# First-layer transposes of the quantised activations: the later row blocks move from the tensor engine to transposing DMAs, with deeper h_i buffering and a reshuffled scalar and vector schedule

A Trainium2 kernel in raw Bass, reviewed for correctness before it was run.

## The reference

~~~python
import numpy as np
import jax
import jax.numpy as jnp
def _softmax(x, axis=-1):
    return jax.nn.softmax(x, axis=axis)
def _gelu(x):
    return jax.nn.gelu(x, approximate=True)
def _silu(x):
    return jax.nn.silu(x)
def _sigmoid(x):
    return jax.nn.sigmoid(x)
def _layernorm(x, axis=-1, eps=1e-05):
    m = jnp.mean(x, axis=axis, keepdims=True)
    v = jnp.var(x, axis=axis, keepdims=True)
    return (x - m) / jnp.sqrt(v + eps)
def _scatter_add(tgt, idx, src, axis=0):
    return tgt.at[idx].add(src)
def _segment_sum(src, seg, n):
    return jax.ops.segment_sum(src, seg, n)
kernel_name = 'mk_adj_preln_d2_adj_r2_83f32d'
def setup_inputs(seed: int=0):
    np.random.seed(seed)
    _w = jnp.asarray
    def _rec_inputs():
        import jax
        import jax.numpy as jnp
        _gk = jax.random.key(seed)
        x = 0.5 + 0.2887 * jax.random.normal(jax.random.fold_in(_gk, 1), (2048, 512), jnp.float32)
        _a = jax.random.bernoulli(jax.random.fold_in(_gk, 2), 0.000976562, (2048, 2048))
        _a = jnp.logical_or(_a, jnp.eye(2048, dtype=bool))
        _af = _a.astype(jnp.float32)
        _af = _af * jax.random.uniform(jax.random.fold_in(_gk, 3), (2048, 2048), jnp.float32, 0.05, 1)
        adj = _af
        return (x, adj)
    x, adj = _rec_inputs()
    def _L0_gnn_setup():
        import jax, jax.numpy as jnp
        import numpy as np
        NBITS = 4
        N_NODES = 4096
        IN_F = 512
        OUT_F = 512
        def _act_quant(x, alpha, b):
            n = float(2 ** b - 1)
            xd = x / alpha
            xc = jnp.minimum(xd, 1.0)
            xq = jnp.round(xc * n) / n
            return xq * alpha
        def _weight_quant(w, alpha, b):
            n = float(2 ** b - 1)
            wd = w / alpha
            wc = jnp.clip(wd, -1.0, 1.0)
            wq = jnp.round(jnp.abs(wc) * n) / n * jnp.sign(wc)
            return wq * alpha
        key = jax.random.key(seed)
        k1, k2, k3 = jax.random.split(key, 3)
        stdv = 1.0 / np.sqrt(OUT_F)
        inp = {'input': jax.random.uniform(k1, (N_NODES, IN_F), dtype=jnp.float32), 'adj': jax.random.uniform(k2, (N_NODES, N_NODES), dtype=jnp.float32), 'adj_scaling_factor': jnp.float32(2.0), 'weight': jax.random.uniform(k3, (IN_F, OUT_F), minval=-stdv, maxval=stdv, dtype=jnp.float32), 'wgt_alpha': jnp.float32(3.0), 'act_alpha': jnp.float32(1.0), 'act_alpha2': jnp.float32(1.0)}
        return inp
    _L0_gnn_all = _L0_gnn_setup()
    _L0_gnn_in = {k: v for k, v in _L0_gnn_all.items() if k in ('adj_scaling_factor', 'weight', 'wgt_alpha', 'act_alpha', 'act_alpha2')}
    del _L0_gnn_all
    def _L1_gnn_setup():
        import jax, jax.numpy as jnp
        import numpy as np
        N, H, E, HEADS = (1500, 512, 10000, 8)
        DK = H // HEADS
        key = jax.random.key(seed)
        k1, k2, k3, k4 = jax.random.split(key, 4)
        inst_feature = jax.random.normal(k1, (N, H), dtype=jnp.float32)
        rel_pair_index = jax.random.randint(k2, (E, 2), 0, N, dtype=jnp.int64)
        agg = jnp.zeros((N, N), dtype=jnp.float32)
        agg = agg.at[rel_pair_index[:, 0], rel_pair_index[:, 1]].set(1.0)
        agg = agg.at[jnp.arange(N), jnp.arange(N)].set(1.0)
        std = float(np.sqrt(2.0 / (H + DK)))
        Wq = jax.random.normal(k3, (H, H), dtype=jnp.float32) * std
        Wk = jax.random.normal(k4, (H, H), dtype=jnp.float32) * std
        bq = jnp.zeros((H,), dtype=jnp.float32)
        bk = jnp.zeros((H,), dtype=jnp.float32)
        return {'inst_feature': inst_feature, 'aggregator_matrix': agg, 'rel_pair_index': rel_pair_index, 'Wq': Wq, 'bq': bq, 'Wk': Wk, 'bk': bk}
    _L1_gnn_all = _L1_gnn_setup()
    _L1_gnn_in = {k: v for k, v in _L1_gnn_all.items() if k in ('rel_pair_index', 'Wq', 'bq', 'Wk', 'bk')}
    del _L1_gnn_all
    return {'x': x, 'adj': adj, 'L0_gnn_adj_scaling_factor': _L0_gnn_in['adj_scaling_factor'], 'L0_gnn_weight': _L0_gnn_in['weight'], 'L0_gnn_wgt_alpha': _L0_gnn_in['wgt_alpha'], 'L0_gnn_act_alpha': _L0_gnn_in['act_alpha'], 'L0_gnn_act_alpha2': _L0_gnn_in['act_alpha2'], 'L1_gnn_rel_pair_index': _L1_gnn_in['rel_pair_index'], 'L1_gnn_Wq': _L1_gnn_in['Wq'], 'L1_gnn_bq': _L1_gnn_in['bq'], 'L1_gnn_Wk': _L1_gnn_in['Wk'], 'L1_gnn_bk': _L1_gnn_in['bk']}
def reference(x, adj, L0_gnn_adj_scaling_factor, L0_gnn_weight, L0_gnn_wgt_alpha, L0_gnn_act_alpha, L0_gnn_act_alpha2, L1_gnn_rel_pair_index, L1_gnn_Wq, L1_gnn_bq, L1_gnn_Wk, L1_gnn_bk):
    import jax
    import jax.numpy as jnp
    def _L0_gnn_ref(input, adj, adj_scaling_factor, weight, wgt_alpha, act_alpha, act_alpha2):
        import jax, jax.numpy as jnp
        import numpy as np
        NBITS = 4
        N_NODES = 4096
        IN_F = 512
        OUT_F = 512
        def _act_quant(x, alpha, b):
            n = float(2 ** b - 1)
            xd = x / alpha
            xc = jnp.minimum(xd, 1.0)
            xq = jnp.round(xc * n) / n
            return xq * alpha
        def _weight_quant(w, alpha, b):
            n = float(2 ** b - 1)
            wd = w / alpha
            wc = jnp.clip(wd, -1.0, 1.0)
            wq = jnp.round(jnp.abs(wc) * n) / n * jnp.sign(wc)
            return wq * alpha
        bit = NBITS
        wb = bit - 1
        mean = jax.lax.stop_gradient(jnp.mean(weight))
        std = jax.lax.stop_gradient(jnp.std(weight, ddof=1))
        w_norm = (weight - mean) / std
        weight_q = _weight_quant(w_norm, wgt_alpha, wb)
        x = _act_quant(input, act_alpha, bit)
        wgt_delta = wgt_alpha / (2 ** (bit - 1) - 1)
        act_delta = act_alpha / (2 ** bit - 1)
        support = jnp.matmul(x / act_delta, weight_q / wgt_delta)
        support = support * act_delta * wgt_delta
        support = jax.nn.relu(support)
        support_q = _act_quant(support, act_alpha2, bit)
        support_delta = act_alpha2 / (2 ** bit - 1)
        output = jnp.matmul(adj / adj_scaling_factor, support_q / support_delta)
        return output * adj_scaling_factor * support_delta
    def _L1_gnn_ref(inst_feature, aggregator_matrix, rel_pair_index, Wq, bq, Wk, bk):
        import jax, jax.numpy as jnp
        import numpy as np
        N, H, E, HEADS = (1500, 512, 10000, 8)
        DK = H // HEADS
        n = inst_feature.shape[0]
        sub = rel_pair_index[:, 0]
        obj = rel_pair_index[:, 1]
        q = (inst_feature[sub] @ Wq.T + bq).reshape(-1, HEADS, DK)
        k = (inst_feature[obj] @ Wk.T + bk).reshape(-1, HEADS, DK)
        att = ((q * k).sum(-1) / np.sqrt(DK)).T.astype(inst_feature.dtype)
        scores = jnp.zeros((HEADS, n, n), dtype=inst_feature.dtype)
        scores = scores.at[:, sub, obj].set(att)
        mask = (1.0 - aggregator_matrix).astype(bool)
        scores = jnp.where(mask[None], -jnp.inf, scores)
        di = jnp.arange(n)
        scores = scores.at[:, di, di].set(1e-07)
        attn = jax.nn.softmax(scores, axis=2)
        aggregator_factor = attn.sum(axis=0) / HEADS
        return aggregator_factor @ inst_feature
    h = jnp.maximum(_layernorm(x, axis=-1), 0.0)
    x = x + _L0_gnn_ref(h, adj, L0_gnn_adj_scaling_factor, L0_gnn_weight, L0_gnn_wgt_alpha, L0_gnn_act_alpha, L0_gnn_act_alpha2)
    h = jnp.maximum(_layernorm(x, axis=-1), 0.0)
    x = x + _L1_gnn_ref(h, adj, L1_gnn_rel_pair_index, L1_gnn_Wq, L1_gnn_bq, L1_gnn_Wk, L1_gnn_bk)
    return x
_drawn_inputs = setup_inputs
def setup_inputs(seed=0):
    import zlib
    import numpy as np
    out = dict(_drawn_inputs(seed))
    spreads = {'L1_gnn_bq': (0.0, 0.1), 'L1_gnn_bk': (0.0, 0.1)}
    factors = {}
    for name, (base, spread) in spreads.items():
        noise = np.random.default_rng([zlib.crc32(name.encode()), seed]).standard_normal(out[name].shape)
        drawn = base * np.exp(spread * noise) if base else spread * noise
        out[name] = jnp.asarray(drawn.astype(out[name].dtype))
    for name, factor in factors.items():
        out[name] = (out[name] * factor).astype(out[name].dtype)
    return out
~~~

## The kernel before

This version passed the check below.

Parts that the change does not touch are left out, as marked.

~~~python
from contextlib import ExitStack
import concourse.bass as bass
from concourse import mybir
ALU = mybir.AluOpType
ACT = mybir.ActivationFunctionType
AX_X = mybir.AxisListType.X
F32 = mybir.dt.float32
F32R = mybir.dt.float32r
BF16 = mybir.dt.bfloat16
U8 = mybir.dt.uint8
I16 = mybir.dt.int16
I32 = mybir.dt.int32
P = 128
EPS = 1e-5
ACT_LEVELS = 15.0
WGT_LEVELS = 7.0
BELOW_ONE = 1.0 - 2.0**-24
S_SCALE, S_WA, S_AA, S_AA2 = range(4)
C_RSC, C_RWA, C_RAA, C_RAA2, C_QIN, C_SUP0, C_SUP, C_OUT0, C_OUT, C_W = range(10)
W_MEAN, W_D, W_SQ, W_VAR, W_INV, W_ROOT, W_SCALE, W_BIAS = range(8)
def gnn_kernel(nc, x, adj, adj_t, weight, scalars, pairs, wq_t, bq, wk_t, bk, is_pair, out):
    N, D = x.shape
    T = N // P
    KD = D // P
    GT = 4
    G = T // GT
    CHUNK = T * P
    PIECE = CHUNK // 4
    NE = pairs.shape[0]
    EP = next(p for p in range(P, 0, -1) if NE % p == 0)
    EC = NE // EP
    HEADS = 8
    DK = D // HEADS
    LAG = 2
    WARM_SUMS, WARM_FIRST, WARM_T, WARM_S = 14, 14, (12, 4), (0, 12)
    RAW = 7
    PARTS = 3
    RING = 4
    ctx = ExitStack()
    with ctx:
        def sb(name, shape, dt):
            return ctx.enter_context(nc.sbuf_tensor(name, shape, dt))
        def ps(name, shape, dt):
            return ctx.enter_context(nc.psum_tensor(name, shape, dt))
        def align(at):
            return (at + 31) // 32 * 32
        def over(name, shape, dt, at):
            return nc.alloc_sbuf_tensor_at(name, shape, dt, offset=at)
        def sem(name):
            return ctx.enter_context(nc.semaphore(name))
        x_sb = sb("x_sb", [P, T, D], F32)
        sup_at = align(nc.sbuf_base)
        sup = sb("sup", [P, T, D], F32R)
        raw_at = align(nc.sbuf_base)
        raw = sb("raw", [P, RAW, CHUNK], F32)
        parts_at = align(nc.sbuf_base)
        hi = sb("hi", [P, PARTS, CHUNK], F32R)
        lo = sb("lo", [P, PARTS, CHUNK], F32R)
        w_sb = sb("w_sb", [P, KD, D], F32)
        w_i_at = align(nc.sbuf_base)
        w_i = sb("w_i", [P, KD, D], I16)
        w_q = sb("w_q", [P, KD, D], BF16)
        ring = sb("ring", [P, RING, D], F32)
        h_i = sb("h_i", [P, 2, D], I16)
        h_qT = sb("h_qT", [P, 2, D], BF16)
        z_sup = sb("z_sup", [P, 2, D], I16)
        junk = sb("junk", [P, CHUNK], U8)
        ident = sb("ident", [P, P], BF16)
        ones = sb("ones", [P, P], F32)
        sc = sb("sc", [P, 4], F32)
        cn = sb("cn", [P, 10], F32)
        below = sb("below", [P, 1], F32)
        screen = sb("screen", [P, T], F32)
        ones_row = sb("ones_row", [P, 2], F32)
        flag = sb("flag", [P, 1], I32)
        w_st = sb("w_st", [P, KD, 6], F32)
        w_half = sb("w_half", [P, 2], F32)
        w_mv = sb("w_mv", [P, 2], F32)
        w_sm = sb("w_sm", [P, 8], F32)
        x0s = sb("x0s", [P, 2], F32)
        st = sb("st", [P, T + 1, 6], F32)
        mv = sb("mv", [P, T, 2], F32)
        ve = sb("ve", [P, T], F32)
        rv = sb("rv", [P, T], F32)
        rs = sb("rs", [P, T], F32)
        nt = sb("nt", [P, T], F32)
        nm = sb("nm", [P, T], F32)
        row = 4 * N
        kT = over("kT", [P, KD, N], F32, sup_at)
        qT = over("qT", [P, KD, N], F32, parts_at)
        wqT_sb = over("wqT_sb", [P, KD, D], F32, parts_at + 4 * row)
        wkT_sb = over("wkT_sb", [P, KD, D], F32, parts_at + 5 * row)
        on_diag = over("on_diag", [P, N], F32, parts_at + 4 * row)
        attn_T = over("attn_T", [P, N], F32, parts_at + 5 * row)
# ... lines 95 to 97 left out
        ident32 = sb("ident32", [P, P], F32)
        bias_q = sb("bias_q", [P, KD], F32)
        bias_k = sb("bias_k", [P, KD], F32)
        pair_sb = over("pair_sb", [P, EC, 2], I32, parts_at)
        pair_at = over("pair_at", [P, EC], I32, parts_at + row)
        row_id = sb("row_id", [P, 1], F32)
        soft = sb("soft", [P, 4], F32)
        h_stage, q_stage, hT_stage, out_stage = (ring[:, b, :] for b in range(RING))
        acc = [ps(f"acc{b}", [P, D], F32) for b in range(8)]
        ps_S = [acc[6], acc[7]]
        psT = [acc[4][:, :].bitcast(BF16)[:, 0:D], acc[5][:, :].bitcast(BF16)[:, 0:D]]
        psT_i = [acc[4][:, :].bitcast(I16)[:, 0:D], acc[5][:, :].bitcast(I16)[:, 0:D]]
        first_ln = [(0, 1), (1, 1)] + [(t, 2) for t in range(2, T, 2)]
        second_ln = [(0, GT)] + [(t, 1) for t in range(GT, T)]
        FIRST = len(first_ln)
        x_loads = [(0, 1), (1, 1), (2, 2)] + [(g * GT, GT) for g in range(1, G)]
        x_in = [sem(f"x_in{n}") for n in range(len(x_loads))]
        w_in = [sem(f"w_in{k}") for k in range(KD)]
        sc_in = sem("sc_in")
        adj_in = [sem(f"adj_in{b}") for b in range(RAW)]
# ... lines 118 to 123 left out
        w_var = sem("w_var")
        w_sd = sem("w_sd")
        w_scale = sem("w_scale")
        w_bias = sem("w_bias")
        w_rounded = sem("w_rounded")
        wq_ready = sem("wq_ready")
        consts_ready = sem("consts_ready")
        x0_summed = sem("x0_summed")
        x0_squared = sem("x0_squared")
        x0_var = sem("x0_var")
        var_ready = sem("var_ready")
        nm_ready = sem("nm_ready")
        inverse_ready = sem("inverse_ready")
        root_ready = sem("root_ready")
        r_ready = sem("r_ready")
        relu_ready = sem("relu_ready")
        hq_ready = sem("hq_ready")
        hqT_in_psum = sem("hqT_in_psum")
        hqT_ready = sem("hqT_ready")
        sup_in_psum = sem("sup_in_psum")
        z_ready = sem("z_ready")
        sup_ready = sem("sup_ready")
        hi_piece = sem("hi_piece")
        lo_piece = sem("lo_piece")
        hi_ready = sem("hi_ready")
        lo_ready = sem("lo_ready")
        screened = sem("screened")
        chunk_used = sem("chunk_used")
        acc_done = sem("acc_done")
        x1_ready = sem("x1_ready")
        yp_ready = sem("yp_ready")
        out_ready = sem("out_ready")
        last_out_ready = sem("last_out_ready")
        out_stored = [sem(f"out_stored{b}") for b in range(RING)]
        row_counted = sem("row_counted")
        flag_sum = sem("flag_sum")
        flag_ready = sem("flag_ready")
# ... lines 161 to 190 left out
        def wait_hi(eng, k):
            if k <= GT:
                eng.wait_ge(hi_piece, 4 * (k + 1))
            else:
                eng.wait_ge(hi_ready, k - GT)
        def wait_lo(eng, k):
            if k <= GT:
                eng.wait_ge(lo_piece, 4 * (k + 1))
            else:
                eng.wait_ge(lo_ready, k - GT)
        def wait_part_free(eng, k):
            if PARTS <= k < PARTS + GT - 1:
                eng.wait_ge(chunk_used, k - PARTS + 1)
            elif k >= PARTS:
                eng.wait_ge(acc_done, k - PARTS + 1)
        halves = [slice(0, D // 2), slice(D // 2, D)]
        last_halves = [(acc[(T - 1) % 8], halves[0]), (acc[(T - 3) % 8], halves[1])]
        def first_no(t):
            return next(n + 1 for n, (a, m) in enumerate(first_ln) if a <= t < a + m)
        def second_no(t):
            return FIRST + next(n + 1 for n, (a, m) in enumerate(second_ln) if a <= t < a + m)
# ... lines 212 to 215 left out
        def one_ahead(eng, *sems):
            for s, step in sems:
                eng.sem_inc(s, step)
        @block.sync
        def _(sp):
# ... lines 221 to 231 left out
            def store(t):
                for n, cols in enumerate([slice(0, D)] if t < T - 1 else halves):
                    if t < T - 1:
                        sp.wait_ge(out_ready, t + 1)
                    else:
                        sp.wait_ge(last_out_ready, n + 1)
                    sp.dma_start(out[t * P:(t + 1) * P, cols], ring[:, t % RING, cols]).then_inc(out_stored[t % RING], 16)
            load_x(0)
            for k in range(KD):
                load_w(k)
            load_x(1)
            load_x(2)
            load_adj(0)
            load_x(3)
            load_adj(1)
            load_x(4)
            load_adj(2)
            load_x(5)
            for k in range(3, RAW):
                load_adj(k)
            nxt = RAW
            for s in range(GT, T):
                upto = min(T, RAW + 2 * (s - GT + 1))
                while nxt < upto:
                    load_adj(nxt)
                    nxt += 1
                for t in (range(GT) if s == GT else [s - 1]):
                    store(t)
            sp.wait_ge(flag_ready, 1)
            found = sp.value_load(flag[0:1, 0:1])
            store(T - 1)
            for b in range(RING):
                sp.wait_ge(out_stored[b], 16 * (T // RING + (b == (T - 1) % RING)))
            with sp.If(found > 0):
                one_ahead(sp, (g_out_stored, 16))
                sp.sem_inc(first_stored, 1)
                sp.dma_start(wqT_sb[:, :, :], wq_t.rearrange("(k p) o -> p k o", p=P)).then_inc(g_weights_in, 16)
                sp.dma_start(wkT_sb[:, :, :], wk_t.rearrange("(k p) o -> p k o", p=P)).then_inc(g_weights_in, 16)
                sp.dma_start(bias_q[:, :], bq).then_inc(g_weights_in, 16)
# ... lines 271 to 284 left out
        def _(act):
            def split_piece(p):
# ... lines 287 to 290 left out
                cols = slice(q * PIECE, (q + 1) * PIECE)
                nc.scalar.activation(hi[:, k % PARTS, cols], raw[:, k % RAW, cols], ACT.Copy).then_inc(hi_piece, 1)
            def split_hi(k):
                act.wait_ge(adj_in[k % RAW], 16 * (k // RAW + 1))
                wait_part_free(act, k)
                nc.scalar.activation(hi[:, k % PARTS, :], raw[:, k % RAW, :], ACT.Copy).then_inc(hi_ready, 1)
            def root(n, a, m):
                act.wait_ge(inverse_ready, n)
                nc.scalar.activation(rs[:, a:a + m], rv[:, a:a + m], ACT.Sqrt).then_inc(root_ready, 1)
            def screen_ones(k):
                act.wait_ge(adj_in[k % RAW], 16 * (k // RAW + 1))
                if k:
                    act.wait_ge(screened, k)
                nc.scalar.activation(junk[:, :], raw[:, k % RAW, :], ACT.Relu, bias=below[:, :],
                                     accum_out=screen[:, k:k + 1]).then_inc(screened, 1)
            def relu1(j):
                act.wait_ge(nm_ready, first_no(j))
                if j >= RING:
                    act.wait_ge(hq_ready, j - RING + 1)
                nc.scalar.activation(ring[:, j % RING, :], x_sb[:, j, :], ACT.Relu,
                                     bias=nm[:, j:j + 1]).then_inc(relu_ready, 1)
            def copy_T(j):
                act.wait_ge(hqT_in_psum, j + 1)
                if j >= 2:
                    act.wait_ge(sup_in_psum, j - 1)
                nc.scalar.activation(h_qT[:, j % 2, :], psT_i[j % 2], ACT.Copy).then_inc(hqT_ready, 1)
            def relu_sup(j):
                act.wait_ge(sup_in_psum, j + 1)
                if j >= 2:
                    act.wait_ge(sup_ready, j - 1)
                nc.scalar.activation(z_sup[:, j % 2, :], ps_S[j % 2][:, :], ACT.Relu,
                                     scale=cn[:, C_SUP:C_SUP + 1]).then_inc(z_ready, 1)
            def relu2(t):
                act.wait_ge(nm_ready, second_no(t))
                if t >= RING:
                    act.wait_ge(out_stored[t % RING], 16 * (t // RING))
                nc.scalar.activation(ring[:, t % RING, :], x_sb[:, t, :], ACT.Relu,
                                     bias=nm[:, t:t + 1]).then_inc(yp_ready, 1)
            def round_w(k):
                nc.scalar.activation(w_i[:, k, :], w_sb[:, k, :], ACT.Identity, bias=ws(W_BIAS),
                                     scale=ws(W_SCALE)).then_inc(w_rounded, 1)
            act.dma_start(sc[:, :], scalars.partition_broadcast(P)).then_inc(sc_in, 16)
            act.wait_ge(x_in[0], 16)
            nc.scalar.activation(junk[:, 0:D], x_sb[:, 0, :], ACT.Copy, accum_out=x0s[:, 0:1]).then_inc(x0_summed, 1)
            act.wait_ge(nm_ready, 1)
            nc.scalar.activation(junk[:, 0:D], x_sb[:, 0, :], ACT.Square, bias=nm[:, 0:1],
                                 accum_out=x0s[:, 1:2]).then_inc(x0_squared, 1)
            relu1(0)
            root(1, *first_ln[0])
            act.wait_ge(w_var, 1)
            W = D * D
            nc.scalar.activation(ws(W_ROOT), ws(W_INV), ACT.Sqrt, scale=-(W - 1.0) / W).then_inc(w_sd, 1)
            root(2, *first_ln[1])
            relu1(1)
            act.wait_ge(w_bias, 1)
            round_w(2)
            for j in range(T + LAG):
                if j < T:
                    copy_T(j)
                if j == 0:
                    round_w(3)
                if j % 2 == 0 and j + 2 < T:
                    n = first_no(j + 2)
                    root(n, *first_ln[n - 1])
                if j + 2 < T:
                    relu1(j + 2)
                if 1 <= j <= T:
                    relu_sup(j - 1)
                if j < T - 2:
                    split_piece(j)
                elif j <= T:
                    split_piece(2 * j - T + 2)
                    split_piece(2 * j - T + 3)
                if j == T + 1:
                    split_hi(GT + 1)
            act.wait_ge(const_ready, 3)
            seen = 0
            for s in range(GT, T):
                a, m = second_ln[s - GT]
                if s + 2 < T:
                    split_hi(s + 2)
                upto = min(s + 3, T, 2 * (s - GT + 1))
                if seen < upto:
                    screen_ones(seen)
                    seen += 1
                root(FIRST + 1 + s - GT, a, m)
                for t in range(a, a + m):
                    relu2(t)
# ... lines 379 to 381 left out
            assert seen == T
            root(FIRST + len(second_ln), T - 1, 1)
            with general(act):
                one_ahead(act, (g_qk_ready, 1))
                act.wait_ge(first_stored, 1)
                act.wait_ge(g_weights_in, 64)
                with act.Fori(0, T) as t:
                    act.wait_ge(g_projected, t + 2)
                    for o in range(KD):
                        nc.scalar.activation(qT[:, o, bass.ds(t * P, P)], acc[1][:, o * P:(o + 1) * P], ACT.Identity,
                                             bias=bias_q[:, o:o + 1])
# ... lines 393 to 395 left out
                with act.Fori(0, T) as t:
# ... lines 397 to 401 left out
                    act.wait_ge(g_out_in_psum, t + 1)
                    for b in range(KD):
                        ins = nc.scalar.activation(attn_T[:, b * D:(b + 1) * D], acc[b][:, :], ACT.Copy)
                    ins.then_inc(g_attnT_ready, 1)
        @block.gpsimd
        def _(pool):
            nc.gpsimd.memset(ident[:, :], 0.0).then_inc(ident_zero, 1)
            nc.gpsimd.memset(ones[:, :], 1.0).then_inc(const_ready, 1)
            pool.wait_ge(ident_zero, 1)
            nc.gpsimd.affine_select(out=ident[:, :], in_=ident[:, :], compare_op=ALU.not_equal, fill=1.0,
                                    base=0, pattern=[[-1, P]], channel_multiplier=1).then_inc(const_ready, 1)
            nc.gpsimd.memset(below[:, :], -BELOW_ONE).then_inc(const_ready, 1)
# ... lines 414 to 421 left out
            def refine(n, a, m, layer):
                r, v, q = rs[:, a:a + m], ve[:, a:a + m], nt[:, a:a + m]
                pool.wait_ge(root_ready, n)
                chain(nc.gpsimd.tensor_tensor(q, r, r, ALU.mult))
# ... lines 426 to 465 left out
        STEPS = 8 + 4 * HEADS - 1
        MASKED = 3e38
        DIAGONAL = 1e-7
        def general_vector(dve):
# ... lines 470 to 489 left out
            with dve.Fori(0, T) as t:
# ... lines 491 to 508 left out
                for h in range(HEADS):
                    dve.wait_ge(g_scores, t * HEADS + (h + 2))
                    for b in range(KD):
                        ins = nc.vector.scalar_tensor_tensor(raw[:, 2, b * D:(b + 1) * D], acc[4 * (h % 2) + b][:, :],
                                                             DK**-0.5, raw[:, 0, b * D:(b + 1) * D], ALU.mult, ALU.mult)
# ... lines 514 to 520 left out
                    if h == 0:
                        ins = nc.vector.tensor_scalar(attn, raw[:, 2, :], soft[:, 3:4], None, ALU.mult)
                    else:
                        ins = nc.vector.scalar_tensor_tensor(attn, raw[:, 2, :], soft[:, 3:4], attn, ALU.mult, ALU.add)
                    if h < HEADS - 1:
# ... lines 526 to 533 left out
        def _(dve):
            done = [0]
            def step(ins):
                done[0] += 1
                ins.then_inc(dve_chain, 1)
                return done[0]
            def chain(ins):
                dve.wait_ge(dve_chain, step(ins))
            def cc(i):
                return cn[:, i:i + 1]
            def scs(i):
                return sc[:, i:i + 1]
            def constants():
                dve.wait_ge(sc_in, 16)
                chain(nc.vector.reciprocal(cn[:, C_RSC:C_RAA2 + 1], sc[:, :]))
                nc.vector.tensor_scalar(cc(C_QIN), cc(C_RAA), ACT_LEVELS, None, ALU.mult)
                nc.vector.tensor_scalar(cc(C_W), cc(C_RWA), WGT_LEVELS, None, ALU.mult)
                nc.vector.scalar_tensor_tensor(cc(C_SUP0), scs(S_AA), 1.0 / WGT_LEVELS, scs(S_WA), ALU.mult, ALU.mult)
                chain(nc.vector.tensor_tensor(cc(C_OUT0), cc(C_RSC), scs(S_SCALE), ALU.mult))
                nc.vector.tensor_tensor(cc(C_SUP), cc(C_SUP0), cc(C_RAA2), ALU.mult)
                nc.vector.scalar_tensor_tensor(cc(C_OUT), cc(C_OUT0), 1.0 / ACT_LEVELS, scs(S_AA2), ALU.mult,
                                               ALU.mult).then_inc(consts_ready, 1)
            def wait_x(t):
                for n, (a, m) in enumerate(x_loads):
                    if a == t:
                        dve.wait_ge(x_in[n], 16)
            def stats(t):
                return nc.vector.bn_stats(st[:, t, :], x_sb[:, t, :])
            def mean_var(after, a, m):
                dve.wait_ge(dve_chain, after)
                for t in range(a, a + m):
                    ins = nc.vector.bn_aggr(mv[:, t, :], st[:, t, :])
                return step(ins)
            def variance(after, a, m):
                dve.wait_ge(dve_chain, after)
                nc.vector.tensor_scalar(ve[:, a:a + m], mv[:, a:a + m, 1], EPS, None, ALU.add).then_inc(var_ready, 1)
            def inverse(n, a, m):
                dve.wait_ge(var_ready, n - 1)
                nc.vector.reciprocal(rv[:, a:a + m], ve[:, a:a + m]).then_inc(inverse_ready, 1)
            def quantise_h(j):
                dve.wait_ge(relu_ready, j + 1)
                dve.wait_ge(r_ready, first_no(j))
                if j >= 2:
                    dve.wait_ge(hqT_in_psum, j - 1)
                nc.vector.tensor_scalar(h_i[:, j % 2, :], ring[:, j % RING, :], rs[:, j:j + 1], ACT_LEVELS, ALU.mult,
                                        ALU.min).then_inc(hq_ready, 1)
            def quantise_sup(i):
                dve.wait_ge(z_ready, i + 1)
                nc.vector.tensor_scalar(sup[:, i, :], z_sup[:, i % 2, :], ACT_LEVELS, None, ALU.min).then_inc(sup_ready, 1)
            def lo_of_piece(p):
                k, q = p // 4, p % 4
                dve.wait_ge(hi_piece, p + 1)
                cols = slice(q * PIECE, (q + 1) * PIECE)
                nc.vector.tensor_tensor(lo[:, k % PARTS, cols], raw[:, k % RAW, cols],
                                        hi[:, k % PARTS, cols].bitcast(F32), ALU.subtract).then_inc(lo_piece, 1)
            def split_lo(k):
                wait_hi(dve, k)
                nc.vector.tensor_tensor(lo[:, k % PARTS, :], raw[:, k % RAW, :], hi[:, k % PARTS, :].bitcast(F32),
                                        ALU.subtract).then_inc(lo_ready, 1)
            def result(t):
                dve.wait_ge(yp_ready, t + 1)
                dve.wait_ge(r_ready, second_no(t))
                nc.vector.scalar_tensor_tensor(ring[:, t % RING, :], ring[:, t % RING, :], rs[:, t:t + 1], x_sb[:, t, :],
                                               ALU.mult, ALU.add).then_inc(out_ready, 1)
            def last_result(t):
                n = FIRST + len(second_ln)
                r, v, q = (z[:, t:t + 1] for z in (rs, ve, nt))
                dve.wait_ge(out_stored[t % RING], 16 * (t // RING))
                relu_at = step(nc.vector.tensor_scalar(ring[:, t % RING, :], x_sb[:, t, :], mv[:, t, 0:1], 0.0,
                                                       ALU.subtract, ALU.max))
                dve.wait_ge(root_ready, n)
# ... lines 605 to 608 left out
                for cols in halves:
                    nc.vector.scalar_tensor_tensor(ring[:, t % RING, cols], ring[:, t % RING, cols], r, x_sb[:, t, cols],
                                                   ALU.mult, ALU.add).then_inc(last_out_ready, 1)
            def w_stats(k):
# ... lines 613 to 624 left out
            chain(w_stats(1))
            nc.vector.bn_aggr(w_half[:, :], w_st[:, 0:KD // 2, :].rearrange("p k s -> p (k s)")).then_inc(w_sum, 1)
            w_stats(2)
            dve.wait_ge(x0_var, 1)
            nc.vector.reciprocal(rv[:, 0:1], ve[:, 0:1]).then_inc(inverse_ready, 1)
            after = step(w_stats(3))
            dve.wait_ge(w_tot, 1)
            nc.vector.tensor_scalar(ws(W_MEAN), ps_S[0][:, 0:1], 1.0 / P, None, ALU.mult)
# ... lines 633 to 637 left out
            wait_x(1)
            stats_at = step(stats(1))
            dve.wait_ge(w_tot, 2)
            chain(nc.vector.tensor_scalar(w_sm[:, W_D:W_SQ + 1], ps_S[1][:, 0:2], 1.0 / P, None, ALU.mult))
            chain(nc.vector.scalar_tensor_tensor(ws(W_VAR), ws(W_D), ws(W_D), ws(W_SQ), ALU.mult, ALU.subtract))
            nc.vector.reciprocal(ws(W_INV), ws(W_VAR)).then_inc(w_var, 1)
            W = D * D
            nc.vector.tensor_tensor(ws(W_MEAN), ws(W_MEAN), ws(W_D), ALU.add)
            nc.vector.tensor_scalar(ws(W_VAR), ws(W_VAR), -W / (W - 1.0), None, ALU.mult)
            variance(mean_var(stats_at, *first_ln[1]), *first_ln[1])
            quantise_h(0)
            dve.wait_ge(w_sd, 1)
            chain(nc.vector.tensor_tensor(ws(W_D), ws(W_ROOT), ws(W_ROOT), ALU.mult))
            nc.vector.tensor_tensor(ws(W_SQ), ws(W_ROOT), cc(C_W), ALU.mult)
            chain(nc.vector.scalar_tensor_tensor(ws(W_D), ws(W_D), -0.5, ws(W_VAR), ALU.mult, ALU.mult))
            nc.vector.scalar_tensor_tensor(ws(W_SCALE), ws(W_D), 1.5, ws(W_SQ), ALU.add, ALU.mult).then_inc(w_scale, 1)
            inverse(2, *first_ln[1])
            dve.wait_ge(w_scale, 1)
            nc.vector.scalar_tensor_tensor(ws(W_BIAS), ws(W_SCALE), -1.0, ws(W_MEAN), ALU.mult, ALU.mult).then_inc(w_bias, 1)
            rounded = [round_w(k) for k in range(KD // 2)]
            for k in range(KD // 2):
                dve.wait_ge(dve_chain, rounded[k])
                clip_w(k)
            wait_x(2)
            stats(2)
            after = step(stats(3))
            for k in range(KD // 2, KD):
                dve.wait_ge(w_rounded, k - KD // 2 + 1)
                clip_w(k)
            variance(mean_var(after, *first_ln[2]), *first_ln[2])
            inverse(3, *first_ln[2])
            nxt = 4
            for j in range(T + 2):
                if j + 1 < T:
                    quantise_h(j + 1)
                if 1 <= j <= T:
                    lo_of_piece(j - 1)
                if nxt < T:
                    wait_x(nxt)
                    ins = stats(nxt)
                    if nxt % 2:
                        n = first_no(nxt)
                        variance(mean_var(step(ins), *first_ln[n - 1]), *first_ln[n - 1])
                        inverse(n, *first_ln[n - 1])
                    nxt += 1
                if 1 <= j <= T:
                    quantise_sup(j - 1)
                if j == T:
                    lo_of_piece(T)
                    lo_of_piece(T + 1)
                if j == T + 1:
                    lo_of_piece(T + 2)
                    lo_of_piece(T + 3)
                    split_lo(GT + 1)
            for s in range(GT, T + 1):
                a, m = second_ln[s - GT]
                sources = ([(t, acc[t % 8], slice(0, D)) for t in range(a, a + m)] if s < T else
                           [(a, bank, cols) for bank, cols in last_halves])
                for n, (t, bank, cols) in enumerate(sources):
                    dve.wait_ge(acc_done, a + n + 1)
                    nc.vector.scalar_tensor_tensor(x_sb[:, t, cols], bank[:, cols], cc(C_OUT), x_sb[:, t, cols],
                                                   ALU.mult, ALU.add).then_inc(x1_ready, 1)
                    if s == T:
                        dve.wait_ge(x1_ready, a + n + 1)
                        ins = nc.vector.bn_stats(st[:, a + n, :], x_sb[:, t, cols])
                if s < T:
                    for t in range(a, a + m):
                        dve.wait_ge(x1_ready, t + 1)
                        ins = stats(t)
                    after = mean_var(step(ins), a, m)
                else:
                    dve.wait_ge(dve_chain, step(ins))
                    after = step(nc.vector.bn_aggr(mv[:, a, :], st[:, a:a + 2, :].rearrange("p h s -> p (h s)")))
                variance(after, a, m)
                inverse(FIRST + 1 + s - GT, a, m)
                if s == T:
                    last_result(a)
# ... lines 715 to 718 left out
                    result(t)
                if s + 2 == T:
                    dve.wait_ge(screened, T)
                    chain(nc.vector.reduce_sum(ones_row[:, 0:1], screen[:, 0:T], AX_X))
                    nc.vector.tensor_scalar(ones_row[:, 1:2], ones_row[:, 0:1], 0.0, None, ALU.is_gt).then_inc(row_counted, 1)
                if s + 1 == T:
                    dve.wait_ge(flag_sum, 1)
                    nc.vector.tensor_copy(flag[:, :], acc[0][:, 0:1]).then_inc(flag_ready, 1)
            with general(dve):
                general_vector(dve)
        @block.tensor
        def _(pe):
            def transposes(j):
                pe.wait_ge(hq_ready, j + 1)
                if j >= 2:
                    pe.wait_ge(hqT_ready, j - 1)
                for k in range(KD):
                    ins = nc.tensor.transpose(psT[j % 2][:, k * P:(k + 1) * P],
                                              h_i[:, j % 2, k * P:(k + 1) * P].bitcast(BF16), ident[:, :])
                ins.then_inc(hqT_in_psum, 1)
            def support(j):
                pe.wait_ge(hqT_ready, j + 1)
                if j == 0:
                    pe.wait_ge(w_var, 1)
                if j >= 2:
                    pe.wait_ge(z_ready, j - 1)
                for k in range(KD):
                    if j == 0:
                        pe.wait_ge(wq_ready, k + 1)
                    ins = nc.tensor.matmul(ps_S[j % 2][:, :], h_qT[:, j % 2, k * P:(k + 1) * P], w_q[:, k, :],
                                           start=(k == 0), stop=(k == KD - 1))
                ins.then_inc(sup_in_psum, 1)
            def part(ring_of, slot, at):
                return ring_of[:, slot, at * P:(at + 1) * P]
            def aggregate_first(j):
                k = j // GT
                pe.wait_ge(sup_ready, j + 1)
                pe.wait_ge(hi_piece, j + 1)
                pe.wait_ge(lo_piece, j + 1)
                for t in range(GT):
# ... lines 759 to 761 left out
                    if j == T - 1:
                        ins.then_inc(acc_done, 1)
                if j % GT == GT - 1 and j < T - 1:
                    ins.then_inc(chunk_used, 1)
            def aggregate(t):
# ... lines 767 to 769 left out
                if t >= 8:
                    pe.wait_ge(x1_ready, t - 8 + 1)
                for bank, cols in [(acc[t % 8], slice(0, D))] if t < T - 1 else last_halves:
                    if t == T - 1 and cols is halves[1]:
                        pe.wait_ge(x1_ready, T - 2)
                    for j in range(T):
                        nc.tensor.matmul(bank[:, cols], part(hi, k % PARTS, j), sup[:, j, cols],
                                         start=(j == 0), stop=False)
                        ins = nc.tensor.matmul(bank[:, cols], part(lo, k % PARTS, j), sup[:, j, cols],
                                               start=False, stop=(j == T - 1))
                    ins.then_inc(acc_done, 1)
            pe.wait_ge(const_ready, 2)
            def warm_up(count):
                for _ in range(count):
                    nc.tensor.matmul(acc[0][:, 0:P], ident[:, :], ident[:, :], start=True, stop=True)
            pe.wait_ge(w_sum, 1)
            nc.tensor.matmul(ps_S[0][:, 0:1], ones[:, :], w_half[:, 0:1], start=True, stop=True).then_inc(w_tot, 1)
            warm_up(WARM_SUMS)
            pe.wait_ge(w_sum, 2)
            nc.tensor.matmul(ps_S[1][:, 0:2], ones[:, :], w_mv[:, :], start=True, stop=True).then_inc(w_tot, 1)
            warm_up(WARM_FIRST)
            for j in range(T + LAG):
                if j < T:
                    transposes(j)
                if j < LAG:
                    warm_up(WARM_T[j])
                if 1 <= j <= T:
                    support(j - 1)
                if j < LAG:
                    warm_up(WARM_S[j])
                if j >= LAG:
                    aggregate_first(j - LAG)
            for t in range(GT, T):
                if t == T - 1:
                    pe.wait_ge(row_counted, 1)
                    pe.wait_ge(x1_ready, 9)
                    nc.tensor.matmul(acc[0][:, 0:1], ones[:, :], ones_row[:, 1:2], start=True, stop=True).then_inc(flag_sum, 1)
                aggregate(t)
            with general(pe):
                one_ahead(pe, (g_projected, 1), (g_scores, 1), (g_attnT_in_psum, 1), (g_out_in_psum, 1))
                pe.wait_ge(first_stored, 1)
# ... lines 811 to 813 left out
                with pe.Fori(0, T) as t:
                    pe.wait_ge(g_h_staged, t + 1)
                    pe.wait_ge(g_hT_ready, t + 1)
                    for k in range(KD):
                        ins = nc.tensor.transpose(acc[0][:, k * P:(k + 1) * P], h_stage[:, k * P:(k + 1) * P], ident32[:, :])
                    ins.then_inc(g_hT_in_psum, 1)
                    pe.wait_ge(g_hT_ready, t + 2)
                    pe.wait_ge(g_qk_ready, t + 1)
                    for bank, w in ((acc[1], wqT_sb), (acc[2], wkT_sb)):
                        for o in range(KD):
                            for k in range(KD):
                                ins = nc.tensor.matmul(bank[:, o * P:(o + 1) * P], w[:, k, o * P:(o + 1) * P],
                                                       hT_stage[:, k * P:(k + 1) * P], start=(k == 0), stop=(k == KD - 1))
                    ins.then_inc(g_projected, 1)
                pe.wait_ge(g_qk_ready, T + 1)
                with pe.Fori(0, T) as t:
                    pe.wait_ge(g_q_staged, t + 1)
                    pe.wait_ge(g_out_ready, t + 1)
                    for h in range(HEADS):
                        if h >= 2:
                            pe.wait_ge(g_scores_read, t * HEADS + (h - 1))
                        lane = slice(DK * (h % 2), DK * (h % 2) + DK)
                        for b in range(KD):
                            ins = nc.tensor.matmul(acc[4 * (h % 2) + b][:, :], q_stage[lane, (h // 2) * P:(h // 2 + 1) * P],
                                                   kT[lane, h // 2, b * D:(b + 1) * D], start=True, stop=True)
# ... lines 839 to 849 left out
def kernel(x, adj, L0_gnn_adj_scaling_factor, L0_gnn_weight, L0_gnn_wgt_alpha, L0_gnn_act_alpha, L0_gnn_act_alpha2,
# ... lines 851 to 855 left out
    N, D = x.shape
    T, GT = N // P, 4
# ... lines 858 to 874 left out
    args = [nc.dram_tensor(n, a.shape, mybir.dt.from_np(a.dtype), kind="ExternalInput").ap() for n, a in arrays.items()]
    out = nc.dram_tensor("out", x.shape, F32, kind="ExternalOutput").ap()
    is_pair = nc.dram_tensor("is_pair", (N, N), F32, kind="Internal").ap()
# ... lines 878 to 881 left out
~~~

## The change

The first eight row blocks of quantised activations are still transposed on the tensor engine through PSUM. From block `TURN = 8` on, the sync queue transposes each int16 block SBUF to SBUF into `h_iT`, which frees the tensor engine for the aggregation matmuls. To hide DMA latency, `h_i` grows to four slots, and ReLU and quantisation of the later blocks run one trip earlier. The layer-norm statistics are pulled forward to feed them.

~~~diff
--- before.py
+++ after.py
@@ -31,8 +31,10 @@
     EC = NE // EP
     HEADS = 8
     DK = D // HEADS
     LAG = 2
+    TURN = 8
+    SLOTS = 4
     WARM_SUMS, WARM_FIRST, WARM_T, WARM_S = 14, 14, (12, 4), (0, 12)
     RAW = 7
     PARTS = 3
     RING = 4
@@ -60,9 +62,10 @@
         w_i_at = align(nc.sbuf_base)
         w_i = sb("w_i", [P, KD, D], I16)
         w_q = sb("w_q", [P, KD, D], BF16)
         ring = sb("ring", [P, RING, D], F32)
-        h_i = sb("h_i", [P, 2, D], I16)
+        h_i = sb("h_i", [P, SLOTS, D], I16)
+        h_iT = sb("h_iT", [P, 2, KD, P], I16)
         h_qT = sb("h_qT", [P, 2, D], BF16)
         z_sup = sb("z_sup", [P, 2, D], I16)
         junk = sb("junk", [P, CHUNK], U8)
         ident = sb("ident", [P, P], BF16)
@@ -138,8 +141,9 @@
         r_ready = sem("r_ready")
         relu_ready = sem("relu_ready")
         hq_ready = sem("hq_ready")
         hqT_in_psum = sem("hqT_in_psum")
+        h_turned = sem("h_turned")
         hqT_ready = sem("hqT_ready")
         sup_in_psum = sem("sup_in_psum")
         z_ready = sem("z_ready")
         sup_ready = sem("sup_ready")
@@ -248,8 +252,13 @@
             load_adj(2)
             load_x(5)
             for k in range(3, RAW):
                 load_adj(k)
+            for j in range(TURN, T):
+                sp.wait_ge(hq_ready, j + 1)
+                if j >= TURN + 2:
+                    sp.wait_ge(hqT_ready, j - 1)
+                sp.dma_start_transpose(h_iT[:, j % 2, :, :], h_i[:, j % SLOTS, :]).then_inc(h_turned, 16)
             nxt = RAW
             for s in range(GT, T):
                 upto = min(T, RAW + 2 * (s - GT + 1))
                 while nxt < upto:
@@ -309,12 +318,17 @@
                     act.wait_ge(hq_ready, j - RING + 1)
                 nc.scalar.activation(ring[:, j % RING, :], x_sb[:, j, :], ACT.Relu,
                                      bias=nm[:, j:j + 1]).then_inc(relu_ready, 1)
             def copy_T(j):
-                act.wait_ge(hqT_in_psum, j + 1)
+                if j < TURN:
+                    act.wait_ge(hqT_in_psum, j + 1)
+                    turned = psT_i[j % 2]
+                else:
+                    act.wait_ge(h_turned, 16 * (j - TURN + 1))
+                    turned = h_iT[:, j % 2, :, :].rearrange("p k i -> p (k i)")
                 if j >= 2:
                     act.wait_ge(sup_in_psum, j - 1)
-                nc.scalar.activation(h_qT[:, j % 2, :], psT_i[j % 2], ACT.Copy).then_inc(hqT_ready, 1)
+                nc.scalar.activation(h_qT[:, j % 2, :], turned, ACT.Copy).then_inc(hqT_ready, 1)
             def relu_sup(j):
                 act.wait_ge(sup_in_psum, j + 1)
                 if j >= 2:
                     act.wait_ge(sup_ready, j - 1)
@@ -348,13 +362,14 @@
                 if j < T:
                     copy_T(j)
                 if j == 0:
                     round_w(3)
-                if j % 2 == 0 and j + 2 < T:
-                    n = first_no(j + 2)
-                    root(n, *first_ln[n - 1])
-                if j + 2 < T:
-                    relu1(j + 2)
+                for t in (j + 2, j + 3):
+                    if t < T and (t < TURN and t == j + 2 or t >= TURN and t == j + 3):
+                        if t % 2 == 0:
+                            n = first_no(t)
+                            root(n, *first_ln[n - 1])
+                        relu1(t)
                 if 1 <= j <= T:
                     relu_sup(j - 1)
                 if j < T - 2:
                     split_piece(j)
@@ -572,11 +587,13 @@
                 nc.vector.reciprocal(rv[:, a:a + m], ve[:, a:a + m]).then_inc(inverse_ready, 1)
             def quantise_h(j):
                 dve.wait_ge(relu_ready, j + 1)
                 dve.wait_ge(r_ready, first_no(j))
-                if j >= 2:
-                    dve.wait_ge(hqT_in_psum, j - 1)
-                nc.vector.tensor_scalar(h_i[:, j % 2, :], ring[:, j % RING, :], rs[:, j:j + 1], ACT_LEVELS, ALU.mult,
+                if SLOTS <= j < SLOTS + TURN:
+                    dve.wait_ge(hqT_in_psum, j - SLOTS + 1)
+                elif j >= SLOTS + TURN:
+                    dve.wait_ge(h_turned, 16 * (j - SLOTS - TURN + 1))
+                nc.vector.tensor_scalar(h_i[:, j % SLOTS, :], ring[:, j % RING, :], rs[:, j:j + 1], ACT_LEVELS, ALU.mult,
                                         ALU.min).then_inc(hq_ready, 1)
             def quantise_sup(i):
                 dve.wait_ge(z_ready, i + 1)
                 nc.vector.tensor_scalar(sup[:, i, :], z_sup[:, i % 2, :], ACT_LEVELS, None, ALU.min).then_inc(sup_ready, 1)
@@ -667,20 +684,22 @@
             variance(mean_var(after, *first_ln[2]), *first_ln[2])
             inverse(3, *first_ln[2])
             nxt = 4
             for j in range(T + 2):
-                if j + 1 < T:
-                    quantise_h(j + 1)
+                for t in (j + 1, j + 2):
+                    if t < T and (t < TURN and t == j + 1 or t == TURN and t == j + 2 or t > TURN and t == j + 2):
+                        quantise_h(t)
                 if 1 <= j <= T:
                     lo_of_piece(j - 1)
-                if nxt < T:
-                    wait_x(nxt)
-                    ins = stats(nxt)
-                    if nxt % 2:
-                        n = first_no(nxt)
-                        variance(mean_var(step(ins), *first_ln[n - 1]), *first_ln[n - 1])
-                        inverse(n, *first_ln[n - 1])
-                    nxt += 1
+                for _ in range(2 if 2 <= j < 4 else 1):
+                    if nxt < T:
+                        wait_x(nxt)
+                        ins = stats(nxt)
+                        if nxt % 2:
+                            n = first_no(nxt)
+                            variance(mean_var(step(ins), *first_ln[n - 1]), *first_ln[n - 1])
+                            inverse(n, *first_ln[n - 1])
+                        nxt += 1
                 if 1 <= j <= T:
                     quantise_sup(j - 1)
                 if j == T:
                     lo_of_piece(T)
@@ -733,9 +752,9 @@
                 if j >= 2:
                     pe.wait_ge(hqT_ready, j - 1)
                 for k in range(KD):
                     ins = nc.tensor.transpose(psT[j % 2][:, k * P:(k + 1) * P],
-                                              h_i[:, j % 2, k * P:(k + 1) * P].bitcast(BF16), ident[:, :])
+                                              h_i[:, j % SLOTS, k * P:(k + 1) * P].bitcast(BF16), ident[:, :])
                 ins.then_inc(hqT_in_psum, 1)
             def support(j):
                 pe.wait_ge(hqT_ready, j + 1)
                 if j == 0:
@@ -788,9 +807,9 @@
             pe.wait_ge(w_sum, 2)
             nc.tensor.matmul(ps_S[1][:, 0:2], ones[:, :], w_mv[:, :], start=True, stop=True).then_inc(w_tot, 1)
             warm_up(WARM_FIRST)
             for j in range(T + LAG):
-                if j < T:
+                if j < TURN:
                     transposes(j)
                 if j < LAG:
                     warm_up(WARM_T[j])
                 if 1 <= j <= T:
~~~

## The check

The check is the build for the chip, then a run in the instruction-level simulator with its race detector on. The run must end, and the outputs must be finite and agree with the reference within bounds. The ways it can end:

A. it passes
B. a data race: two accesses to the same memory (SBUF, PSUM or DRAM) that nothing orders, a PSUM bank conflict among them
C. a semaphore race: a wait that different increments can meet, or an increment or clear that is not ordered with a wait and can change what the wait sees
D. deadlock or hang: instructions wait on each other for ever, whether the build finds the cycle, the simulator stops, or the run times out
E. NaN or inf turns up in an output or on the way
F. wrong values: finite, but they differ from the reference by more than the check allows
G. a read of memory that was never written or still holds another tile's data, or an access out of bounds
H. the build refuses the kernel: no space, an operand or instruction that the hardware rules do not allow, or a check of the builder such as low-precision accumulation
I. the chip stops the program with an error

## The review, before the run

Sizes: T = 16, KD = 4, TURN = 8, SLOTS = 4. Blocks 0–7 use PE transposes and blocks 8–15 use DMAs.

**Completion of the transposes (`h_turned`): least trust.** Eight DMAs add 16 each to one semaphore. `copy_T(j)` waits for `16 * (j - TURN + 1)`, so the question is whether DMA j+1 can be in flight at that wait.
- DMA 9 needs only `sp.wait_ge(hq_ready, 10)`. The `hqT_ready` wait starts at `j >= TURN + 2`, which is 10.
- `hq_ready` 10 comes from `quantise_h(9)`. That needs `relu1(9)`, issued in ACT trip 6, and `hqT_in_psum >= 6`. Neither follows `copy_T(8)`, which is in ACT trip 8.
- So DMAs 8 and 9 are unordered with each other, and both are unordered with the wait for 16.
- For j >= 9, DMA j+1 needs `hqT_ready >= j`, which is only `copy_T(j-1)`, plus `relu1(j+1)` from ACT trip j-2. Adjacent DMAs overlap at each wait except the last.

The Trainium skill's page "DMA: Bandwidth & Descriptors" says that up to 16 engines each add their own share. It also says DMAs of one queue do not complete in FIFO order, and that two in-flight DMAs on one semaphore can fill each other's count. Some of DMA 8's shares plus some of DMA 9's can therefore reach 16 while slot 0 of `h_iT` is partly unwritten.

The rest of the kernel avoids this pattern. `x_in`, `w_in`, `adj_in` and `out_stored` are per load or per slot, and `g_weights_in` is awaited at its total of 64. Two semaphores indexed by `j % 2` would remove the ambiguity here, because DMA j+2 already follows `copy_T(j)`.

**`h_iT` reuse.** DMA j overwrites slot `j % 2` after `hqT_ready >= j - 1`, so `copy_T(j-2)` is done. Safe once the ambiguity above is removed.

**`h_i` reuse.** Blocks 4–11 wait `hqT_in_psum >= j - 3`, at most 8, which matches the eight PE transposes. Blocks 12–15 wait `h_turned` at 16, 32, 48 and 64. `quantise_h(12)` also follows `relu1(12)`, which is behind `copy_T(9)`, so this wait adds little beyond the wait for 32.

**Other buffers.** `h_qT` is still guarded by `sup_in_psum >= j - 1`. `ring` is still guarded by `hq_ready >= j - 3`. `psT` is used for blocks 0–7 only, and support waits on `hqT_ready`.

**Trip coverage.** ACT issues `relu1(7)` and `relu1(8)` in trip 5, then one per trip up to 15 in trip 12. DVE issues `quantise_h(7)` and `quantise_h(8)` in trip 6, then one per trip up to 15 in trip 13. Each block appears once, in order.

**Deadlock.**
- `root(6)` in ACT trip 5 needs `inverse(6)`, now in DVE trip 3. `root(7)` in ACT trip 7 needs DVE trip 5. `root(8)` in trip 9 needs trip 7, and `root(9)` in trip 11 needs trip 9.
- `copy_T(8)` in ACT trip 8 needs `quantise_h(8)` in DVE trip 6.
- SP holds back `load_adj(7)` until DMA 15 is issued. The first phase reads chunks 0–5 only, and all of these are loaded earlier. No cycle found.

**Space.** The change adds 2 KiB to `h_i` and 2 KiB for `h_iT`. The visible tensors total about 206.7 KiB of roughly 208 KiB usable. This is tight, but it fits if the omitted lines are overlays.

**Layout and rules.** The transpose is of a 2-byte dtype, 128 partitions, on an HWDGE queue, with an SBUF destination. All transposes are on one stream, so crossbar corruption does not apply. `h_iT[p, k, i]` flattened as `p (k i)` matches the PE layout if the three-dimensional output is blocked by k. That and the acceptance of int16 are not proved by the visible code.

**Numerics.** Values 0–15 pass through the same int16 to bf16 copy as before.

Chances: A 0.25, B 0.07, C 0.52, D 0.02, E 0.01, F 0.04, G 0.01, H 0.07, I 0.01.

Forecast: C

## The result

The version failed with a semaphore race.

~~~text
SemaphoreRace: Activation (I-329) waits for semaphore $142 h_turned >= 16, which can be met by SP (I-80) (incremented it to 16) and also by SP (I-82) (incremented it to 32): on hardware the wait may pass after either.
~~~

## The repair

A later version passed the same check. Against the failing version:

~~~diff
--- before.py
+++ after.py
@@ -136,19 +136,19 @@
         x0_var = sem("x0_var")
         var_ready = sem("var_ready")
         nm_ready = sem("nm_ready")
         inverse_ready = sem("inverse_ready")
         root_ready = sem("root_ready")
         r_ready = sem("r_ready")
         relu_ready = sem("relu_ready")
         hq_ready = sem("hq_ready")
         hqT_in_psum = sem("hqT_in_psum")
-        h_turned = sem("h_turned")
+        h_turned = [sem(f"h_turned{b}") for b in range(2)]
         hqT_ready = sem("hqT_ready")
         sup_in_psum = sem("sup_in_psum")
         z_ready = sem("z_ready")
         sup_ready = sem("sup_ready")
         hi_piece = sem("hi_piece")
         lo_piece = sem("lo_piece")
         hi_ready = sem("hi_ready")
         lo_ready = sem("lo_ready")
         screened = sem("screened")
@@ -251,19 +251,19 @@
             load_x(4)
             load_adj(2)
             load_x(5)
             for k in range(3, RAW):
                 load_adj(k)
             for j in range(TURN, T):
                 sp.wait_ge(hq_ready, j + 1)
                 if j >= TURN + 2:
                     sp.wait_ge(hqT_ready, j - 1)
-                sp.dma_start_transpose(h_iT[:, j % 2, :, :], h_i[:, j % SLOTS, :]).then_inc(h_turned, 16)
+                sp.dma_start_transpose(h_iT[:, j % 2, :, :], h_i[:, j % SLOTS, :]).then_inc(h_turned[j % 2], 16)
             nxt = RAW
             for s in range(GT, T):
                 upto = min(T, RAW + 2 * (s - GT + 1))
                 while nxt < upto:
                     load_adj(nxt)
                     nxt += 1
                 for t in (range(GT) if s == GT else [s - 1]):
                     store(t)
             sp.wait_ge(flag_ready, 1)
@@ -317,19 +317,19 @@
                 if j >= RING:
                     act.wait_ge(hq_ready, j - RING + 1)
                 nc.scalar.activation(ring[:, j % RING, :], x_sb[:, j, :], ACT.Relu,
                                      bias=nm[:, j:j + 1]).then_inc(relu_ready, 1)
             def copy_T(j):
                 if j < TURN:
                     act.wait_ge(hqT_in_psum, j + 1)
                     turned = psT_i[j % 2]
                 else:
-                    act.wait_ge(h_turned, 16 * (j - TURN + 1))
+                    act.wait_ge(h_turned[j % 2], 16 * ((j - TURN) // 2 + 1))
                     turned = h_iT[:, j % 2, :, :].rearrange("p k i -> p (k i)")
                 if j >= 2:
                     act.wait_ge(sup_in_psum, j - 1)
                 nc.scalar.activation(h_qT[:, j % 2, :], turned, ACT.Copy).then_inc(hqT_ready, 1)
             def relu_sup(j):
                 act.wait_ge(sup_in_psum, j + 1)
                 if j >= 2:
                     act.wait_ge(sup_ready, j - 1)
                 nc.scalar.activation(z_sup[:, j % 2, :], ps_S[j % 2][:, :], ACT.Relu,
@@ -585,19 +585,19 @@
             def inverse(n, a, m):
                 dve.wait_ge(var_ready, n - 1)
                 nc.vector.reciprocal(rv[:, a:a + m], ve[:, a:a + m]).then_inc(inverse_ready, 1)
             def quantise_h(j):
                 dve.wait_ge(relu_ready, j + 1)
                 dve.wait_ge(r_ready, first_no(j))
                 if SLOTS <= j < SLOTS + TURN:
                     dve.wait_ge(hqT_in_psum, j - SLOTS + 1)
                 elif j >= SLOTS + TURN:
-                    dve.wait_ge(h_turned, 16 * (j - SLOTS - TURN + 1))
+                    dve.wait_ge(h_turned[j % 2], 16 * ((j - SLOTS - TURN) // 2 + 1))
                 nc.vector.tensor_scalar(h_i[:, j % SLOTS, :], ring[:, j % RING, :], rs[:, j:j + 1], ACT_LEVELS, ALU.mult,
                                         ALU.min).then_inc(hq_ready, 1)
             def quantise_sup(i):
                 dve.wait_ge(z_ready, i + 1)
                 nc.vector.tensor_scalar(sup[:, i, :], z_sup[:, i % 2, :], ACT_LEVELS, None, ALU.min).then_inc(sup_ready, 1)
             def lo_of_piece(p):
                 k, q = p // 4, p % 4
                 dve.wait_ge(hi_piece, p + 1)
                 cols = slice(q * PIECE, (q + 1) * PIECE)
~~~

## Why

**The lines.** The sync queue issues eight transposing DMAs, for blocks 8 to 15, and all raise one semaphore: `sp.dma_start_transpose(h_iT[:, j % 2, :, :], h_i[:, j % SLOTS, :]).then_inc(h_turned, 16)`. The scalar engine takes the running total as proof about one particular DMA: `act.wait_ge(h_turned, 16 * (j - TURN + 1))`. That holds only if a later DMA cannot add to the count while an earlier one is unfinished. Nothing in the code gives that order.

**The arithmetic of the message.** On the scalar engine the value 16 occurs only for j = 8, since 16 * (8 - 8 + 1) = 16. So the reported wait is the one in `copy_T(8)`. The two increments, to 16 and to 32, belong to the first and second DMAs of the loop, blocks 8 and 9.

Block 9's DMA waits only for `sp.wait_ge(hq_ready, j + 1)`, that is 10. The guard on `hqT_ready` begins at `if j >= TURN + 2:`, which is block 10. The value 10 of `hq_ready` comes from `quantise_h(9)`. That needs `relu1(9)`, issued in trip 6 of the scalar loop, and `hqT_in_psum` at 6. `copy_T(8)` is in trip 8. So both DMAs can be in flight before the wait for 16 is passed, and no wait makes block 9's DMA follow block 8's completion. Either increment can satisfy the wait, as the tool says.

**The same pattern later.** DMA j+1 needs `hqT_ready >= j`, which `copy_T(j-1)` supplies, so it may run beside DMA j while `copy_T(j)` waits. The vector engine reads the same total in `dve.wait_ge(h_turned, 16 * (j - SLOTS - TURN + 1))` before overwriting a source slot of `h_i`. Only the first finding is printed, so whether the tool would have reported these waits too is not shown.

**The repair.** `h_turned` becomes two semaphores, and the increment goes to `h_turned[j % 2]`. Blocks 8, 10, 12 and 14 share one; 9, 11, 13 and 15 share the other. The next DMA on the same semaphore is DMA j+2. It waits for `hqT_ready >= j + 1`, which comes only after `copy_T(j)`. That copy has itself waited for the full count of DMA j. Hence each semaphore has at most one DMA in flight while the scalar engine waits on it.

The new target, `16 * ((j - TURN) // 2 + 1)`, gives 16, 16, 32, 32, 48, 48, 64, 64, which matches four DMAs on each semaphore. The vector waits become 16, 16, 32, 32 for blocks 12 to 15. Block 12 reuses the source slot of block 8, and 16 on semaphore 0 now means block 8 alone.

This is a cure and does not merely silence the check: the existing guard on `hqT_ready`, unchanged, now orders every pair of DMAs that share a semaphore. All four edits serve it, and the diff contains nothing unrelated. The rest of the change (four slots, earlier ReLU and statistics, the omitted PE transposes) stayed and passed, so none of it had to be undone to clear the report.

**Alternative.** Keeping one semaphore and making the sync queue wait for the previous DMA's total before issuing the next would also order the increments, at the price of overlap. Not run.

## On a chip

It could do harm on a chip: part of block 9's completions could fill the count while block 8's transpose is unfinished, so `copy_T(8)` could read bytes of `h_iT` that the transpose has not yet written, and the output could be silently wrong. This rests on the Trainium skill's page "DMA: Bandwidth & Descriptors", which reports stale reads on trn2 when two DMAs in flight share a semaphore. That measurement was not made with transposing DMAs, and no chip run of this kernel is shown.

## The review in hindsight

The forecast was right and named the exact pair. The deciding step was to notice that the `hqT_ready` guard starts at block 10, and to trace `hq_ready` 10 back to `relu1(9)` in scalar trip 6, before `copy_T(8)` in trip 8. The proposed cure, two semaphores indexed by `j % 2`, is the one that later passed, for the reason given there.

One flaw is real. Under `h_i` reuse it wrote "so this wait adds little beyond the wait for 32". That leans on `copy_T(9)`'s wait, which suffers the same ambiguity. With one engine behind, block 8 at 15 shares, block 9 at 15 and block 10 at 2, the total is 32 while block 8 is still running, and `quantise_h(12)` could overwrite its source. The review should have listed the vector waits with the fault.

Its open doubts on space, int16 and the layout of the three-dimensional output are settled, as far as the check goes, by the repaired version's pass, which keeps all three.

## What to carry to other kernels

When work moves from an in-order engine to DMAs, do not carry over a running count on one semaphore if two of the DMAs can be in flight together at a wait for less than their sum: issue order on a queue does not give completion order. For each wait on a DMA semaphore, list every DMA that can already be issued at that moment. If two or more of them can be in flight together on that semaphore and the target is below their sum, give each in-flight slot its own semaphore. Then check that the next DMA on that semaphore is issued only after a wait for the previous one's full count, and recompute the targets of every reader, those that guard the source buffer included.
